# A change to a kernel

A Trainium2 kernel in raw Bass. Each change is traced through the code before it is run; then its result is given, and at the end why.

## The inputs

From the reference program:

~~~python
kernel_name = 'mk_adaln_ffn_d1_seqx_r4_936328'
_drawn_inputs = setup_inputs
def setup_inputs(seed: int=0):
    np.random.seed(seed)
    _w = jnp.asarray
    def _rec_inputs():
        import jax
        import jax.numpy as jnp
        _rk = jax.random.key(seed)
        x = -1.394e-06 + 0.9999 * jax.random.normal(jax.random.fold_in(_rk, 1), (16, 256, 512), jnp.float32)
        _lenS = 256 - jax.random.randint(jax.random.fold_in(_rk, 7), (16,), 0, max(1, 256 // 4) + 1, jnp.int32)
        _lenS2 = 256 - jax.random.randint(jax.random.fold_in(_rk, 8), (16,), 0, max(1, 256 // 4) + 1, jnp.int32)
        cond_2048 = -0.00499425 + 1.0058 * jax.random.normal(jax.random.fold_in(_rk, 11), (16, 512), jnp.float32)
        return (x, cond_2048)
    x, cond_2048 = _rec_inputs()
    def _L0_cond_setup():
        import jax, jax.numpy as jnp
        import numpy as np
        B, T, D = (16, 128, 512)
        key = jax.random.key(seed)
        k0, k1, k2, k3 = jax.random.split(key, 4)
        scale = 1.0 / np.sqrt(D)
        return {'initial_state': jax.random.normal(k0, (B, D), jnp.float32), 'inputs': jax.random.normal(k1, (B, T, D), jnp.float32), 'W_ih': jax.random.normal(k2, (D, 3 * D), jnp.float32) * scale, 'W_hh': jax.random.normal(k3, (D, 3 * D), jnp.float32) * scale, 'b_ih': jnp.zeros((3 * D,), jnp.float32), 'b_hh': jnp.zeros((3 * D,), jnp.float32)}
    _L0_cond_all = _L0_cond_setup()
    _L0_cond_in = {k: v for k, v in _L0_cond_all.items() if k in ('W_ih', 'W_hh', 'b_ih', 'b_hh')}
    del _L0_cond_all
    def _L0_ffn_setup():
        import jax, jax.numpy as jnp
        import numpy as np
        TOP_K = 2
        key = jax.random.key(seed)
        ks = jax.random.split(key, 5)
        B, T, D, E, H = (4, 512, 512, 8, 352)
        s = 1.0 / np.sqrt(D)
        sh = 1.0 / np.sqrt(H)
        return {'x': jax.random.normal(ks[0], (B, T, D), dtype=jnp.float32), 'Wg': jax.random.normal(ks[1], (E, D), dtype=jnp.float32) * s, 'W1': jax.random.normal(ks[2], (E, H, D), dtype=jnp.float32) * s, 'W2': jax.random.normal(ks[3], (E, H, D), dtype=jnp.float32) * s, 'W3': jax.random.normal(ks[4], (E, D, H), dtype=jnp.float32) * sh}
    _L0_ffn_all = _L0_ffn_setup()
    _L0_ffn_in = {k: v for k, v in _L0_ffn_all.items() if k in ('Wg', 'W1', 'W2', 'W3')}
    del _L0_ffn_all
    return {'x': x, 'cond_2048': cond_2048, 'L0_cond_W_ih': _L0_cond_in['W_ih'], 'L0_cond_W_hh': _L0_cond_in['W_hh'], 'L0_cond_b_ih': _L0_cond_in['b_ih'], 'L0_cond_b_hh': _L0_cond_in['b_hh'], 'L0_ffn_Wg': _L0_ffn_in['Wg'], 'L0_ffn_W1': _L0_ffn_in['W1'], 'L0_ffn_W2': _L0_ffn_in['W2'], 'L0_ffn_W3': _L0_ffn_in['W3']}
def setup_inputs(seed=0):
    import zlib
    import numpy as np
    out = dict(_drawn_inputs(seed))
    spreads = {'L0_cond_b_ih': (0.0, 0.1), 'L0_cond_b_hh': (0.0, 0.323)}
    factors = {'cond_2048': 3.616}
    for name, (base, spread) in spreads.items():
        noise = np.random.default_rng([zlib.crc32(name.encode()), seed]).standard_normal(out[name].shape)
        drawn = base * np.exp(spread * noise) if base else spread * noise
        out[name] = jnp.asarray(drawn.astype(out[name].dtype))
    for name, factor in factors.items():
        out[name] = (out[name] * factor).astype(out[name].dtype)
    return out
~~~

## The kernel

This version passes the check below. Lines that stand in the diff are not repeated here, as marked.

~~~python
from contextlib import ExitStack
import concourse.bass as bass
from concourse import mybir
F32 = mybir.dt.float32
F32R = mybir.dt.float32r
F16 = mybir.dt.float16
I32 = mybir.dt.int32
U32 = mybir.dt.uint32
ALU = mybir.AluOpType
ACT = mybir.ActivationFunctionType
AX_X = mybir.AxisListType.X
AX_XY = mybir.AxisListType.XY
RMAX = bass.bass_isa.ReduceOp.max
P = 128
def gru_moe_kernel(nc, x_feat, x_tok, h0_feat, w_hh, b_feat, w_gate, w_units, w_inproj, out):
    CHUNKS, _, K, TOK = x_feat.shape
    B = h0_feat.shape[2]
    D = K * P
# ... lines 19 to 46 stand in the diff
    FFN_OPS = 4
    with ExitStack() as ctx:
        def sb(name, shape, dt=F32):
            return ctx.enter_context(nc.sbuf_tensor(name, shape, dt))
        def ps(name, shape):
            return ctx.enter_context(nc.psum_tensor(name, shape, F32))
        def sem(name):
            return ctx.enter_context(nc.semaphore(name))
        ident = sb("ident", [P, P])
        iota_e = sb("iota_e", [P, E])
        zeros_r = sb("zeros_r", [P, P], F32R)
        whh = sb("whh", [P, 2, K, M * P], F16)
        bias = sb("bias", [P, 2, M])
        gi_bias = sb("gi_bias", [P, M])
        bhn = sb("bhn", [P, K, B])
        wg_raw = sb("wg_raw", [P, K, E])
        wg = sb("wg", [P, K, P], F32R)
        mags = sb("mags", [P, 8])
        spare = sb("spare", [P, 1])
        sc = sb("sc", [P, 8])
        h_now = sb("h_now", [P, 2, K, B])
        h_parts = sb("h_parts", [P, K, 2, B], F16)
        h_log = sb("h_log", [P, K, TOK])
        rz1 = sb("rz1", [P, 2 * K, B])
        rz = sb("rz", [P, 2 * K, B])
        rzs = sb("rzs", [P, 2 * K, B])
        hn1 = sb("hn1", [P, K, B])
        hn = sb("hn", [P, K, B])
        rh = sb("rh", [P, K, B])
        npre = sb("npre", [P, K, B])
        nt = sb("nt", [P, K, B])
        zh = sb("zh", [P, K, B])
        omz = sb("omz", [P, K, B])
        nmix = sb("nmix", [P, K, B])
        x_raw = sb("x_raw", [P, K, TOK])
        x_split = sb("x_split", [P, 2, K, TOK], F32R)
        wi_split = sb("wi_split", [P, 2, UCOLS], F32R)
        gi = sb("gi", [P, 2, M, TOK])
# ... lines 85 to 91 stand in the diff
        hid_split = sb("hid_split", [P, 2, 2, TOK], F32R)
        scT = sb("scT", [2 * E, TOK])
        score = sb("score", [P, TT, E])
        score1 = sb("score1", [P, TT, E])
        top = sb("top", [P, TT, 8])
        top_i = sb("top_i", [P, TT, 8], U32)
        top_f = sb("top_f", [P, TT, 8])
        gap = sb("gap", [P, TT])
        prob = sb("prob", [P, 2, TT])
        w_1 = sb("w_1", [P, TT, E])
        w_2 = sb("w_2", [P, TT, E])
        w_te = sb("w_te", [P, TT, E])
        wT = sb("wT", [E, TOK])
        w_exp = sb("w_exp", [P, 2, TOK])
        y_sb = sb("y_sb", [P, TT, D])
        w_dram = nc.dram_tensor("w_scratch", [E, TOK], F32, kind="Internal").ap()
        y_ps = ps("y_ps", [P, TT, 512])
        a_ps = ps("a_ps", [P, 512])
# ... lines 110 to 115 stand in the diff
        mag_ready = sem("mag_ready")
        gh_ready = sem("gh_ready")
        gru_ops = sem("gru_ops")
        sig_rz = sem("sig_rz")
        tanh_n = sem("tanh_n")
# ... lines 121 to 132 stand in the diff
        a_mm = sem("a_mm")
        b_mm = sem("b_mm")
        sig_a = sem("sig_a")
        ffn_ops = sem("ffn_ops")
        hid_hi = sem("hid_hi")
        f_hi = sem("f_hi")
        f_lo = sem("f_lo")
        score_mm = sem("score_mm")
        route_ops = sem("route_ops")
        score_T = sem("score_T")
        probs = sem("probs")
        w_T = sem("w_T")
        wT_out = sem("wT_out")
        w_loaded = [sem("w_even_loaded"), sem("w_odd_loaded")]
        y_read = sem("y_read")
        xres_loaded = sem("xres_loaded")
        stored = sem("stored")
# ... lines 150 to 165 stand in the diff
                group(CHUNKS - 1, g, True, False, True)
            finish(CHUNKS - 1)
            start(CHUNKS, False, True)
            with eng.Fori(0, GROUPS) as g:
                group(CHUNKS, g, False, False, True)
            finish(CHUNKS)
        def step_no(c, g, s):
# ... lines 173 to 183 stand in the diff
                eng.wait_ge(const_ready, 2)
            else:
                nc.vector.memset(spare[:], 0.0)
        block = ctx.enter_context(nc.Block())
        @block.sync
        def _(sp):
            sp.dma_start(whh_raw[:], w_hh).then_inc(loaded, 16)
# ... lines 191 to 226 stand in the diff
            pool.wait_ge(const_ready, 1)
            nc.gpsimd.affine_select(out=ident[:], in_=ident[:], compare_op=ALU.not_equal, fill=1.0,
                                    base=0, pattern=[[-1, P]], channel_multiplier=1
                                    ).then_inc(const_ready, 1)
            pool.wait_ge(const_ready, 2)
            pool.wait_ge(setup, 3)
            nc.gpsimd.partition_all_reduce(mags[:, 4:5], mags[:, 2:3], P, RMAX).then_inc(mag_ready, 1)
            nc.gpsimd.partition_all_reduce(mags[:, 5:6], mags[:, 3:4], P, RMAX).then_inc(mag_ready, 1)
            for f in range(CHUNKS):
                if f:
                    pool.wait_ge(stored, 16 * f)
                pool.dma_start(y_sb[:], x_tok[bass.ds(f * TOK, TOK), :].rearrange(
                    "(t p) d -> p t d", p=P)).then_inc(xres_loaded, 16)
                pool.wait_ge(route_ops, N_ROUTE * (f + 1))
                if f:
                    for e in range(2):
                        pool.wait_ge(w_loaded[e], 16 * (E // 2) * f)
# ... lines 244 to 306 stand in the diff
                            nc.scalar.activation(sig[:], a_ps[:], ACT.Sigmoid, scale=scale(SC_IH)
                                                 ).then_inc(sig_a, 1)
                            if i + 1 < UG:
                                split_wu(c, g, i + 1)
# ... lines 311 to 321 stand in the diff
            def chain(ins):
                done[0] += 1
                ins.then_inc(setup, 1)
# ... lines 325 to 330 stand in the diff
            chain(V.tensor_scalar(mags[:, 3:4], mags[:, 3:4], 1.0, None, ALU.max))
            dve.wait_ge(mag_ready, 2)
            chain(V.tensor_scalar(mags[:, 4:6], mags[:, 4:6], 2.0 ** -40, None, ALU.max))
            chain(V.tensor_scalar(sc[:, SC_PW:SC_PH + 1].bitcast(I32), mags[:, 4:6].bitcast(I32),
                                  0x7F800000, None, ALU.bitwise_and))
            chain(V.tensor_scalar(sc[:, SC_W:SC_H + 1].bitcast(I32), sc[:, SC_PW:SC_PH + 1].bitcast(I32),
                                  -1.0, float((127 + 14 + 127) << 23), ALU.mult, ALU.add))
            chain(V.tensor_scalar(sc[:, SC_IH:SC_IH + 1], scale(SC_PH), 2.0 ** -14, None, ALU.mult))
            chain(V.tensor_scalar(sc[:, SC_INV:SC_INV + 1], scale(SC_PW), 2.0 ** -14, scale(SC_IH),
                                  ALU.mult, ALU.mult))
            chain(V.tensor_scalar(sc[:, SC_NH:SC_NH + 1], scale(SC_H), -1.0, None, ALU.mult))
            chain(V.tensor_scalar(whh[:, 0], whh_raw[:], scale(SC_W), None, ALU.mult))
            chain(V.scalar_tensor_tensor(out=whh[:, 1], in0=whh_raw[:], scalar=scale(SC_W),
                                         in1=whh[:, 0], op0=ALU.mult, op1=ALU.subtract))
            chain(V.tensor_scalar(h_now[:, 0], h_now[:, 1], scale(SC_H), None, ALU.mult))
            chain(V.tensor_copy(h_parts[:, :, 0], h_now[:, 0]))
            chain(V.tensor_tensor(h_parts[:, :, 1], h_now[:, 0], h_parts[:, :, 0], ALU.subtract))
            chain(V.tensor_copy(gi_bias[:], bias[:, 0]))
            chain(V.tensor_tensor(gi_bias[:, 0:2 * K], bias[:, 0, 0:2 * K], bias[:, 1, 0:2 * K], ALU.add))
            chain(V.tensor_copy(bhn[:], bias[:, 1, 2 * K:M].unsqueeze(2).to_broadcast([P, K, B])))
            chain(V.memset(zeros_r[:].bitcast(F32), 0.0))
            for k in range(K):
                V.tensor_copy(wg[:, k], zeros_r[:].bitcast(F32))
            for e in range(E):
                chain(V.memset(iota_e[:, e:e + 1], float(e)))
# ... lines 356 to 375 stand in the diff
                    ins.then_inc(route_ops, 1)
                    n[0] += 1
# ... lines 378 to 386 stand in the diff
                settle(nc.vector)
                for t in range(TT):
                    op(V.max(top[:, t], score[:, t]), t == TT - 1)
                settle(nc.vector)
                for t in range(TT):
# ... lines 392 to 397 stand in the diff
                                       ALU.is_equal, ALU.mult), False)
                for t in range(TT):
                    op(V.tensor_scalar(w_2[:, t], iota_e[:], top_f[:, t, 1:2], prob[:, 1, t:t + 1],
                                       ALU.is_equal, ALU.mult), t == TT - 1)
# ... lines 402 to 419 stand in the diff
                at = g * (GS * B) + s * B
# ... lines 421 to 431 stand in the diff
                after(RZ_A)
                op(V.scalar_tensor_tensor(out=rz[:], in0=gh_ps[:, 0:2 * K, 1, :], scalar=inv,
                                          in1=rz1[:], op0=ALU.mult, op1=ALU.add))
                op(V.scalar_tensor_tensor(out=hn1[:], in0=gh_ps[:, 2 * K:M, 0, :], scalar=inv,
                                          in1=bhn[:], op0=ALU.mult, op1=ALU.add))
                after(HN_A)
                op(V.scalar_tensor_tensor(out=hn[:], in0=gh_ps[:, 2 * K:M, 1, :], scalar=inv,
                                          in1=hn1[:], op0=ALU.mult, op1=ALU.add))
                after(HN_B)
                dve.wait_ge(sig_rz, t + 1)
                op(V.tensor_tensor(rh[:], rzs[:, 0:K], hn[:], ALU.mult))
                after(R_HN)
                op(V.tensor_tensor(npre[:], rh[:], gi_c[:, 2 * K:M], ALU.add))
                op(V.tensor_tensor(zh[:], rzs[:, K:2 * K], h_now[:, now], ALU.mult))
                op(V.tensor_scalar(omz[:], rzs[:, K:2 * K], scale(SC_NH), scale(SC_H), ALU.mult, ALU.add))
                after(ONE_Z)
                dve.wait_ge(tanh_n, t + 1)
                op(V.tensor_tensor(nmix[:], nt[:], omz[:], ALU.mult))
                after(N_MIX)
                op(V.tensor_tensor(h_now[:, new], nmix[:], zh[:], ALU.add))
                after(H_NEW)
                op(V.tensor_copy(h_parts[:, :, 0], h_now[:, new]))
                after(H_HI)
# ... lines 455 to 490 stand in the diff
                                            ).then_inc(ffn_ops, 1)
            def finish(c):
                f = c - 1
                dve.wait_ge(wu_used, SPLITS + UNITS * (f + 1))
# ... lines 495 to 509 stand in the diff
                            mm = pe.matmul(gh_ps[:, m].rearrange("p a b -> p (a b)"),
                                           whh[:, part, k, m * P:(m + 1) * P],
# ... lines 512 to 535 stand in the diff
                        mm = pe.matmul(dst[:], wu_split[:, u % SPLITS, a, col + k * P:col + (k + 1) * P],
                                       f_split[:, b, k], start=(i == 0 and k == 0),
                                       stop=(i == 2 and k == K - 1))
                mm.then_inc(signal, 1)
            def down(c, g, u):
                n = unit_no(c, g, u)
                pe.wait_ge(ffn_ops, FFN_OPS * (n + 1) + HID_LO)
                for t in range(TT):
                    for a, b in PARTS:
                        mm = pe.matmul(y_ps[:, t], hid_split[:, u % 2, a, t * P:(t + 1) * P],
# ... lines 546 to 591 stand in the diff
    import concourse.bacc as bacc
    from concourse import mybir as mb
    from concourse.bass_utils import run_bass_kernel_spmd
    x = np.asarray(x)
# ... lines 596 to 620 stand in the diff
        "x_feat": x_feat,
        "x_tok": x_tok,
        "h0_feat": feat(np.asarray(cond_2048).T),
        "w_hh": feat(np.asarray(L0_cond_W_hh)),
        "b_feat": b_feat,
        "w_gate": feat(np.asarray(L0_ffn_Wg).T),
# ... lines 627 to 633 stand in the diff
    gru_moe_kernel(nc, *args, y)
    r = run_bass_kernel_spmd(nc, [{f"in_{n}": a for n, a in arrays.items()}], core_ids=[0])
    return np.ascontiguousarray(r.results[0]["out_y"].reshape(T, B, D).transpose(1, 0, 2))
~~~

## The check

Each version is built for the chip and then run in the instruction-level simulator with its race detector on. The run must end, and the outputs must be finite and agree with the reference within bounds. A version can fail by a data race, a semaphore race, a deadlock, NaN or inf, wrong values, a read of memory that it has not written, or a refusal by the build. The simulator fills memory that was never written with NaN and refuses most reads of bytes that still belong to an earlier tile.

## Change 1, to the kernel above

~~~diff
--- before.py
+++ after.py
@@ -19,28 +19,35 @@
     M = 3 * K
     E = w_gate.shape[2]
     UNITS = w_units.shape[0]
-    PER_E = UNITS // E
-    GROUPS = w_inproj.shape[0]
+    GROUPS = 2
     STEPS = TOK // B
     GS = STEPS // GROUPS
     UG = UNITS // GROUPS
-    MG = M // GROUPS
+    EG = E // GROUPS
+    HE = UNITS * P // E
+    WI = w_inproj.shape[0]
+    MW = M // WI
+    assert WI == 2 + GROUPS and UG * P == EG * HE
     TT = TOK // P
     W1, W2, W3 = 0, K * P, 2 * K * P
     UCOLS = 3 * K * P
     SPLITS = 3
-    assert UG % SPLITS == 0 and UG % 2 == 0 and MG * K * P == UCOLS
-    BLOCKS = [
-        [("A", 0), ("B", 0), ("G", 0)],
-        [("A", 1), ("B", 1), ("Y", 0)],
-        [("A", 2), ("B", 2)],
-        [("Y", 1), ("A", 3), ("B", 3)],
-        [("G", 1), ("Y", 2), ("A", 4)],
-        [("B", 4), ("Y", 3)],
-        [("A", 5), ("B", 5), ("Y", 4)],
-        [("G", 2), ("Y", 5)],
-    ]
-    assert GS == len(BLOCKS)
+    assert MW * K * P == UCOLS and UG % 2 == 1 and EG % 2 == 0
+    order = []
+    for u in range(UG):
+        order += [("A", u), ("B", u)] + [("Y", u - 1)] * (u > 0)
+        order += [("G", (u - 3) // 3)] * (u in (3, 6))
+    order += [("G", MW - 1), ("Y", UG - 1)]
+    BLOCKS = [order[len(order) * s // GS:len(order) * (s + 1) // GS] for s in range(GS)]
+    def experts_of(u):
+        rows = []
+        for e in range(u * P // HE, ((u + 1) * P - 1) // HE + 1):
+            r0, r1 = max(0, e * HE - u * P), min(P, (e + 1) * HE - u * P)
+            if r0 == 32 and r1 > 64:
+                rows.append((e, r0, 64))
+                r0 = 64
+            rows.append((e, r0, r1))
+        return rows
     (RZ_A, RZ_B, HN_A, HN_B, R_HN, N_PRE, Z_H, ONE_Z, N_MIX, H_NEW, H_HI, H_LO, H_LOG) = range(1, 14)
     GRU_OPS = 13
     (SILU, GATED, WEIGHTED, HID_LO) = range(1, 5)
@@ -85,7 +92,7 @@
         assert M * TOK == K * M * P
         whh_raw = gi[:, 1].rearrange("p a b -> p (a b)").rearrange("p (k m) -> p k m", k=K)
         f_split = sb("f_split", [P, 2, K, TOK], F32R)
-        w_raw = sb("w_raw", [P, UCOLS])
+        w_raw = sb("w_raw", [P, 2, UCOLS])
         wu_split = sb("wu_split", [P, SPLITS, 2, UCOLS], F32R)
         sig = sb("sig", [P, TOK])
         hid = sb("hid", [P, TOK])
@@ -110,6 +117,7 @@
         b_ps = ps("b_ps", [P, 512])
         gh_ps = ps("gh_ps", [P, M, 2, B])
         misc_ps = ps("misc_ps", [P, 512])
+        GI_BANKS = (misc_ps, b_ps, misc_ps)
         loaded = sem("loaded")
         const_ready = sem("const_ready")
         setup = sem("setup")
@@ -121,12 +129,12 @@
         x_loaded = sem("x_loaded")
         x_hi = sem("x_hi")
         x_lo = sem("x_lo")
-        wi_loaded = sem("wi_loaded")
+        wi_loaded = [sem("wi_loaded_0"), sem("wi_loaded_1")]
         wi_hi = sem("wi_hi")
         wi_lo = sem("wi_lo")
         gi_mm = sem("gi_mm")
         gi_ready = sem("gi_ready")
-        wu_loaded = sem("wu_loaded")
+        wu_loaded = [sem("wu_loaded_0"), sem("wu_loaded_1")]
         wu_hi = sem("wu_hi")
         wu_lo = sem("wu_lo")
         wu_used = sem("wu_used")
@@ -150,16 +158,21 @@
         SC_W, SC_H, SC_INV, SC_IH, SC_NH, SC_PW, SC_PH = range(7)
         def scale(i):
             return sc[:, i:i + 1]
-        def walk(eng, start, group, finish):
+        def walk(eng, prep, start, group, finish):
+            prep(0, False)
+            start(-1, True, False)
             with eng.Fori(0, GROUPS) as g:
                 group(-1, g, False, True, False)
+            prep(1, False)
             start(0, True, False)
             with eng.Fori(0, GROUPS) as g:
                 group(0, g, True, True, False)
+            prep(2, False)
             with eng.Fori(1, CHUNKS - 1) as c:
                 start(c, True, True)
                 with eng.Fori(0, GROUPS) as g:
                     group(c, g, True, True, True)
+                prep(c + 2, True)
                 finish(c)
             start(CHUNKS - 1, False, True)
             with eng.Fori(0, GROUPS) as g:
@@ -173,11 +186,15 @@
             return c * STEPS + g * GS + s
         def unit_no(c, g, u):
             return (c - 1) * UNITS + g * UG + u
-        def piece_no(c, g, j):
-            return (c + 1) * M + g * MG + j
-        def group_no(c, g):
-            return (c + 1) * GROUPS + g
+        def wi_no(c, p):
+            return (c + 1) * WI + p
+        def gate_no(c, p, j):
+            return (c + 1) * M + p * MW + j
+        CREDIT = 1
+        def prev_in_ring(n, u):
+            return n - SPLITS if u >= SPLITS else n - u - (UG - u) % SPLITS - ((UG - u) % SPLITS == 0) * SPLITS
         N_ROUTE = 6 + 2 * TT + 3 * TT
+        GAP = 5 + 2 * TT
         N_SETUP = 20 + E
         def settle(eng):
             if eng is nc.sync:
@@ -191,36 +208,38 @@
             sp.dma_start(h_now[:, 1], h0_feat).then_inc(loaded, 16)
             sp.dma_start(bias[:], b_feat).then_inc(loaded, 16)
             sp.dma_start(wg_raw[:], w_gate).then_inc(loaded, 16)
-            def load_x(n):
+            def prep(n, ffn):
                 settle(nc.sync)
-                sp.wait_ge(x_lo, n)
-                sp.dma_start(x_raw[:], x_feat[bass.ds(n, 1)].rearrange("o p k t -> (o p) k t")
+                sp.wait_ge(x_lo, n + CREDIT)
+                sp.dma_start(x_raw[:], x_feat[bass.ds(n % CHUNKS, 1)].rearrange("o p k t -> (o p) k t")
                              ).then_inc(x_loaded, 16)
+                load_wi(wi_no(n - 1, 0), 0, 0, wi_no(n - 1, 0), (n - 2) * UNITS - 1 if ffn else None)
+            def load_wi(w, row, slot, wi_split_no, units):
+                settle(nc.sync)
+                sp.wait_ge(wi_lo, wi_split_no + CREDIT)
+                if units is not None:
+                    settle(nc.sync)
+                    sp.wait_ge(wu_lo, units + 1 + CREDIT)
+                sp.dma_start(w_raw[:, slot], w_inproj[bass.ds(row, 1)].rearrange("o p n -> (o p) n")
+                             ).then_inc(wi_loaded[slot], 16)
             def start(c, proj, ffn):
                 if proj:
-                    load_x(c + 1)
+                    load_wi(wi_no(c, 1), 1, 1, wi_no(c, 0), unit_no(c, 0, 0) if ffn else None)
             def group(c, g, rec, proj, ffn):
                 if proj:
-                    settle(nc.sync)
-                    sp.wait_ge(wi_lo, group_no(c, g))
-                    if ffn:
-                        settle(nc.sync)
-                        sp.wait_ge(wu_lo, unit_no(c, g, 0))
-                    sp.dma_start(w_raw[:], w_inproj[bass.ds(g, 1)].rearrange("o p n -> (o p) n")
-                                 ).then_inc(wi_loaded, 16)
+                    load_wi(wi_no(c, 2 + g), 2 + g, 0, wi_no(c, 1 + g), unit_no(c, g, 0) - 1 if ffn else None)
                 if ffn:
                     for u in range(UG):
                         n = unit_no(c, g, u)
                         settle(nc.sync)
-                        sp.wait_ge(wu_lo, n)
-                        if proj and u == 0:
+                        sp.wait_ge(wu_lo, n + (u == 0) + CREDIT)
+                        if proj and u < 2:
                             settle(nc.sync)
-                            sp.wait_ge(wi_lo, group_no(c, g) + 1)
-                        sp.dma_start(w_raw[:],
+                            sp.wait_ge(wi_lo, wi_no(c, 2 + g) + u + CREDIT)
+                        sp.dma_start(w_raw[:, (u + 1) % 2],
                                      w_units[bass.ds(g * UG + u, 1)].rearrange("o p n -> (o p) n")
-                                     ).then_inc(wu_loaded, 16)
-            load_x(0)
-            walk(sp, start, group, lambda c: None)
+                                     ).then_inc(wu_loaded[(u + 1) % 2], 16)
+            walk(sp, prep, start, group, lambda c: None)
         @block.gpsimd
         def _(pool):
             nc.gpsimd.memset(ident[:], 0.0).then_inc(const_ready, 1)
@@ -244,63 +263,69 @@
                 pool.dma_start(w_dram, wT[:]).then_inc(wT_out, 16)
                 pool.wait_ge(wT_out, 16 * (f + 1))
                 for e in range(E):
-                    n = f * UNITS + (e - 1) * PER_E
-                    if e == 0:
-                        pool.wait_ge(ffn_ops, FFN_OPS * (f * UNITS + 1))
-                    if e > 1:
-                        pool.wait_ge(ffn_ops, FFN_OPS * (n + 1))
+                    last = UNITS * f - 1 if e < 2 else UNITS * f + ((e - 1) * HE - 1) // P
+                    pool.wait_ge(ffn_ops, FFN_OPS * (last + 1) + WEIGHTED)
                     pool.dma_start(w_exp[:, e % 2], w_dram[e:e + 1, :].to_broadcast([P, TOK])
                                    ).then_inc(w_loaded[e % 2], 16)
-                pool.wait_ge(y_read, TT * (f + 1))
+                pool.wait_ge(y_read, TT * (f + 1) + CREDIT)
                 pool.dma_start(out[bass.ds(f * TOK, TOK), :].rearrange("(t p) d -> p t d", p=P),
                                y_sb[:]).then_inc(stored, 16)
             pool.wait_ge(stored, 16 * CHUNKS)
         @block.scalar
         def _(act):
+            def prep(n, ffn):
+                act.wait_ge(x_loaded, 16 * (n + 1))
+                act.wait_ge(gi_mm, M * n + CREDIT)
+                nc.scalar.copy(x_split[:, 0], x_raw[:]).then_inc(x_hi, 1)
+                split_wi(n - 1, 0, 0)
+            def split_wi(c, p, slot):
+                there = c + 2 if slot else (c + 1) * (WI - 1) + (p - 1 if not isinstance(p, int) or p else 0) + 1
+                act.wait_ge(wi_loaded[slot], 16 * there)
+                act.wait_ge(gi_mm, gate_no(c, p, 0) + CREDIT)
+                nc.scalar.copy(wi_split[:, 0], w_raw[:, slot]).then_inc(wi_hi, 1)
+            def split_wu(c, g, u):
+                n = unit_no(c, g, u)
+                there = ((c - 1) * GROUPS + g) * ((UG + (u + 1) % 2) // 2) + u // 2 + 1
+                act.wait_ge(wu_loaded[(u + 1) % 2], 16 * there)
+                act.wait_ge(wu_used, prev_in_ring(n, u) + 1 + SPLITS)
+                nc.scalar.copy(wu_split[:, u % SPLITS, 0], w_raw[:, (u + 1) % 2]).then_inc(wu_hi, 1)
+            def take_gi(c, p, j, src):
+                act.wait_ge(gi_mm, gate_no(c, p, j) + 1 + CREDIT)
+                m = p * MW + j
+                nc.scalar.activation(gi[:, bass.ds((c + 1) % 2, 1), bass.ds(m, 1), :], src[:], ACT.Identity,
+                                     bias=gi_bias[:, bass.ds(m, 1)]).then_inc(gi_ready, 1)
             def start(c, proj, ffn):
-                if proj:
-                    split_x(c + 1)
                 if ffn:
                     f = c - 1
-                    act.wait_ge(gru_ops, GRU_OPS * STEPS * c)
-                    act.wait_ge(b_mm, UNITS * f)
+                    act.wait_ge(gru_ops, GRU_OPS * STEPS * c + CREDIT)
+                    act.wait_ge(b_mm, UNITS * f + CREDIT)
                     nc.scalar.copy(f_split[:, 0], h_log[:]).then_inc(f_hi, 1)
-                    act.wait_ge(route_ops, (N_ROUTE) * f + N_ROUTE - 3 * TT - 1)
+                if proj:
+                    for j in range(MW):
+                        take_gi(c, 0, j, GI_BANKS[j])
+                    split_wi(c, 1, 1)
+                if ffn:
+                    act.wait_ge(route_ops, N_ROUTE * f + GAP)
                     nc.scalar.activation(prob[:, 0], gap[:], ACT.Sigmoid).then_inc(probs, 1)
                     nc.scalar.activation(prob[:, 1], gap[:], ACT.Sigmoid, scale=-1.0).then_inc(probs, 1)
-            def split_x(n):
-                act.wait_ge(x_loaded, 16 * (n + 1))
-                act.wait_ge(gi_mm, M * n)
-                nc.scalar.copy(x_split[:, 0], x_raw[:]).then_inc(x_hi, 1)
-            def split_wi(c, g):
-                act.wait_ge(wi_loaded, 16 * (group_no(c, g) + 1))
-                act.wait_ge(gi_mm, piece_no(c, g, 0))
-                nc.scalar.copy(wi_split[:, 0], w_raw[:]).then_inc(wi_hi, 1)
-            def split_wu(c, g, u):
-                n = unit_no(c, g, u)
-                act.wait_ge(wu_loaded, 16 * (n + 1))
-                act.wait_ge(wu_used, n + 1)
-                nc.scalar.copy(wu_split[:, u % SPLITS, 0], w_raw[:]).then_inc(wu_hi, 1)
+                if proj:
+                    for j in range(MW):
+                        take_gi(c, 1, j, GI_BANKS[j])
             def group(c, g, rec, proj, ffn):
-                if proj:
-                    split_wi(c, g)
                 if ffn:
                     split_wu(c, g, 0)
+                if proj:
+                    split_wi(c, 2 + g, 0)
                 for s in range(GS):
                     if rec:
                         t = step_no(c, g, s)
-                        act.wait_ge(gru_ops, GRU_OPS * t + RZ_B)
+                        act.wait_ge(gru_ops, GRU_OPS * t + RZ_B + CREDIT)
                         nc.scalar.activation(rzs[:], rz[:], ACT.Sigmoid).then_inc(sig_rz, 1)
-                        act.wait_ge(gru_ops, GRU_OPS * t + N_PRE)
+                        act.wait_ge(gru_ops, GRU_OPS * t + N_PRE + CREDIT)
                         nc.scalar.activation(nt[:], npre[:], ACT.Tanh).then_inc(tanh_n, 1)
                     for kind, i in BLOCKS[s]:
                         if kind == "G" and proj:
-                            n = piece_no(c, g, i)
-                            act.wait_ge(gi_mm, n + 1)
-                            nc.scalar.activation(gi[:, bass.ds((c + 1) % 2, 1), bass.ds(g * MG + i, 1), :],
-                                                 misc_ps[:], ACT.Identity,
-                                                 bias=gi_bias[:, bass.ds(g * MG + i, 1)]
-                                                 ).then_inc(gi_ready, 1)
+                            take_gi(c, 2 + g, i, misc_ps)
                         if kind == "A" and ffn:
                             n = unit_no(c, g, i)
                             act.wait_ge(a_mm, n + 1)
@@ -311,11 +336,11 @@
                         if kind == "B" and ffn:
                             n = unit_no(c, g, i)
                             act.wait_ge(ffn_ops, FFN_OPS * (n + 1) + WEIGHTED)
-                            act.wait_ge(wu_used, n + 2)
+                            act.wait_ge(wu_used, n + SPLITS - (1 if i else 0))
                             nc.scalar.copy(hid_split[:, i % 2, 0], hid[:]).then_inc(hid_hi, 1)
+            act.sem_inc(gi_ready, CREDIT)
             act.wait_ge(setup, N_SETUP)
-            split_x(0)
-            walk(act, start, group, lambda c: None)
+            walk(act, prep, start, group, lambda c: None)
         @block.vector
         def _(dve):
             done = [0]
@@ -325,6 +350,9 @@
                 dve.wait_ge(setup, done[0])
             V = nc.vector
             dve.sem_inc(ffn_ops, FFN_OPS)
+            dve.sem_inc(wu_lo, 1 + CREDIT)
+            for credited in (x_lo, wi_lo, gru_ops, y_read):
+                dve.sem_inc(credited, CREDIT)
             dve.wait_ge(loaded, 64)
             chain(V.tensor_reduce(mags[:, 2:3], whh_raw[:], AX_XY, ALU.max, apply_absolute_value=True))
             chain(V.tensor_reduce(mags[:, 3:4], h_now[:, 1], AX_XY, ALU.max, apply_absolute_value=True))
@@ -356,20 +384,22 @@
             chain(V.tensor_copy(wg[:, :, 0:E], wg_raw[:]))
             chain(V.tensor_tensor(wg[:, :, E:2 * E], wg_raw[:], wg[:, :, 0:E].bitcast(F32), ALU.subtract))
             assert done[0] == N_SETUP, done[0]
-            def split_x(n):
+            def prep(n, ffn):
                 dve.wait_ge(x_hi, n + 1)
                 V.tensor_tensor(x_split[:, 1], x_raw[:], x_split[:, 0].bitcast(F32), ALU.subtract
                                 ).then_inc(x_lo, 1)
-            def split_wi(c, g):
-                dve.wait_ge(wi_hi, group_no(c, g) + 1)
-                V.tensor_tensor(wi_split[:, 1], w_raw[:], wi_split[:, 0].bitcast(F32), ALU.subtract
+                split_wi(n - 1, 0, 0)
+            def split_wi(c, p, slot):
+                dve.wait_ge(wi_hi, wi_no(c, p) + 1)
+                V.tensor_tensor(wi_split[:, 1], w_raw[:, slot], wi_split[:, 0].bitcast(F32), ALU.subtract
                                 ).then_inc(wi_lo, 1)
             def split_wu(c, g, u):
                 dve.wait_ge(wu_hi, unit_no(c, g, u) + 1)
-                V.tensor_tensor(wu_split[:, u % SPLITS, 1], w_raw[:],
+                V.tensor_tensor(wu_split[:, u % SPLITS, 1], w_raw[:, (u + 1) % 2],
                                 wu_split[:, u % SPLITS, 0].bitcast(F32), ALU.subtract
                                 ).then_inc(wu_lo, 1)
-            def route(f):
+            def route(c, proj):
+                f = c - 1
                 base = N_ROUTE * f
                 n = [0]
                 def op(ins, wait=True):
@@ -378,9 +408,11 @@
                     if wait:
                         dve.wait_ge(route_ops, base + n[0])
                 dve.wait_ge(score_mm, f + 1)
-                op(V.tensor_copy(scT[:], misc_ps[0:2 * E, :]), False)
+                op(V.tensor_copy(scT[:], a_ps[0:2 * E, :]), False)
+                if proj:
+                    split_wi(c, 1, 1)
                 dve.wait_ge(score_T, f + 1)
-                halves = misc_ps[:, 0:TT * 2 * E].rearrange("p (t e) -> p t e", t=TT)
+                halves = b_ps[:, 0:TT * 2 * E].rearrange("p (t e) -> p t e", t=TT)
                 op(V.tensor_scalar(score1[:], halves[:, :, 0:E], scale(SC_IH), None, ALU.mult))
                 op(V.scalar_tensor_tensor(out=score[:], in0=halves[:, :, E:2 * E], scalar=scale(SC_IH),
                                           in1=score1[:], op0=ALU.mult, op1=ALU.add))
@@ -392,6 +424,7 @@
                     op(V.max_index(top_i[:, t], top[:, t], score[:, t]), t == TT - 1)
                 op(V.tensor_copy(top_f[:], top_i[:]))
                 op(V.tensor_tensor(gap[:], top[:, :, 0], top[:, :, 1], ALU.subtract))
+                assert n[0] == GAP
                 dve.wait_ge(probs, 2 * (f + 1))
                 for t in range(TT):
                     op(V.tensor_scalar(w_1[:, t], iota_e[:], top_f[:, t, 0:1], prob[:, 0, t:t + 1],
@@ -402,18 +435,17 @@
                 for t in range(TT):
                     op(V.tensor_tensor(w_te[:, t], w_1[:, t], w_2[:, t], ALU.add), False)
                 dve.wait_ge(w_T, f + 1)
-                dve.wait_ge(wT_out, 16 * f)
-                op(V.tensor_copy(wT[:], misc_ps[0:E, :]), False)
+                dve.wait_ge(xres_loaded, 16 * c)
+                op(V.tensor_copy(wT[:], a_ps[0:E, :]), False)
                 assert n[0] == N_ROUTE, n[0]
             def start(c, proj, ffn):
-                if proj:
-                    split_x(c + 1)
-                if ffn:
-                    f = c - 1
-                    dve.wait_ge(f_hi, f + 1)
+                if ffn:
+                    dve.wait_ge(f_hi, c)
                     V.tensor_tensor(f_split[:, 1], h_log[:], f_split[:, 0].bitcast(F32), ALU.subtract
                                     ).then_inc(f_lo, 1)
-                    route(f)
+                    route(c, proj)
+                elif proj:
+                    split_wi(c, 1, 1)
             def gru_step(c, g, s):
                 t = step_no(c, g, s)
                 now, new = s % 2, (s + 1) % 2
@@ -421,11 +453,11 @@
                 gi_c = gi[:, bass.ds(c % 2, 1), :, bass.ds(at, B)].rearrange("p o m b -> p (o m) b")
                 inv = scale(SC_INV)
                 def after(k):
-                    dve.wait_ge(gru_ops, GRU_OPS * t + k)
+                    dve.wait_ge(gru_ops, GRU_OPS * t + k + CREDIT)
                 def op(ins):
                     ins.then_inc(gru_ops, 1)
                 if s == 0:
-                    dve.wait_ge(gi_ready, M * (c + 1))
+                    dve.wait_ge(gi_ready, M * (c + 1) + CREDIT)
                 dve.wait_ge(gh_ready, t + 1)
                 op(V.scalar_tensor_tensor(out=rz1[:], in0=gh_ps[:, 0:2 * K, 0, :], scalar=inv,
                                           in1=gi_c[:, 0:2 * K], op0=ALU.mult, op1=ALU.add))
@@ -455,36 +487,37 @@
                 op(V.tensor_tensor(h_parts[:, :, 1], h_now[:, new], h_parts[:, :, 0], ALU.subtract))
                 op(V.tensor_copy(h_log[:, :, bass.ds(at, B)], h_now[:, new]))
             def group(c, g, rec, proj, ffn):
-                if proj:
-                    split_wi(c, g)
                 if ffn:
                     split_wu(c, g, 0)
+                if proj:
+                    split_wi(c, 2 + g, 0)
                 for s in range(GS):
                     if rec:
                         gru_step(c, g, s)
                     for kind, i in BLOCKS[s] if ffn else []:
                         n = unit_no(c, g, i)
+                        at = FFN_OPS * (n + 1)
                         if kind == "A":
                             dve.wait_ge(sig_a, n + 1)
-                            dve.wait_ge(ffn_ops, FFN_OPS * (n + 1))
+                            dve.wait_ge(ffn_ops, at)
                             V.scalar_tensor_tensor(out=hid[:], in0=a_ps[:], scalar=scale(SC_IH),
                                                    in1=sig[:], op0=ALU.mult, op1=ALU.mult
                                                    ).then_inc(ffn_ops, 1)
-                            if i + 1 < UG:
-                                split_wu(c, g, i + 1)
                         if kind == "B":
-                            at = FFN_OPS * (n + 1)
-                            dve.wait_ge(b_mm, n + 1)
+                            dve.wait_ge(b_mm, n + 1 + CREDIT)
                             dve.wait_ge(ffn_ops, at + SILU)
                             V.scalar_tensor_tensor(out=hid[:], in0=b_ps[:], scalar=scale(SC_IH),
                                                    in1=hid[:], op0=ALU.mult, op1=ALU.mult
                                                    ).then_inc(ffn_ops, 1)
-                            e = i // PER_E
-                            if i % PER_E == 0:
-                                dve.wait_ge(w_loaded[e], 16 * ((c - 1) * (E // 2) + g + 1))
-                            dve.wait_ge(ffn_ops, at + GATED)
-                            V.tensor_tensor(hid[:], hid[:], w_exp[:, e],
-                                            ALU.mult).then_inc(ffn_ops, 1)
+                            for e, r0, r1 in experts_of(i):
+                                if e * HE >= i * P:
+                                    dve.wait_ge(w_loaded[e % 2], 16 * ((c - 1) * (E // 2) + g * (EG // 2) + e // 2 + 1))
+                                if r0 == 0:
+                                    dve.wait_ge(ffn_ops, at + GATED)
+                                ins = V.tensor_tensor(hid[r0:r1], hid[r0:r1], w_exp[r0:r1, e % 2], ALU.mult)
+                            ins.then_inc(ffn_ops, 1)
+                            if i + 1 < UG:
+                                split_wu(c, g, i + 1)
                             dve.wait_ge(hid_hi, n + 1)
                             V.tensor_tensor(hid_split[:, i % 2, 1], hid[:],
                                             hid_split[:, i % 2, 0].bitcast(F32), ALU.subtract
@@ -495,15 +528,16 @@
                 dve.wait_ge(xres_loaded, 16 * (f + 1))
                 for t in range(TT):
                     V.tensor_tensor(y_sb[:, t], y_ps[:, t], y_sb[:, t], ALU.add).then_inc(y_read, 1)
-            split_x(0)
-            walk(dve, start, group, finish)
+            walk(dve, prep, start, group, finish)
         @block.tensor
         def _(pe):
             PARTS = ((0, 0), (0, 1), (1, 0))
             pe.sem_inc(wu_used, SPLITS)
+            for credited in (gi_mm, b_mm):
+                pe.sem_inc(credited, CREDIT)
             def recur(c, g, s):
                 t = step_no(c, g, s)
-                pe.wait_ge(gru_ops, GRU_OPS * t)
+                pe.wait_ge(gru_ops, GRU_OPS * t + CREDIT)
                 for m in range(M):
                     for k in range(K):
                         for part in range(2):
@@ -512,24 +546,27 @@
                                            h_parts[:, k].rearrange("p a b -> p (a b)"),
                                            start=(k == 0 and part == 0), stop=(k == K - 1 and part == 1))
                 mm.then_inc(gh_ready, 1)
-            def project(c, g, j):
-                n = piece_no(c, g, j)
+            def project(c, p, j, dst, before):
                 if j == 0:
-                    pe.wait_ge(x_lo, c + 2)
-                    pe.wait_ge(wi_lo, group_no(c, g) + 1)
-                pe.wait_ge(gi_ready, n)
+                    pe.wait_ge(x_lo, c + 2 + CREDIT)
+                    pe.wait_ge(wi_lo, wi_no(c, p) + 1 + CREDIT)
+                pe.wait_ge(gi_ready, gate_no(c, p, j) + 1 - before + CREDIT)
                 for i, (a, b) in enumerate(PARTS):
                     for k in range(K):
-                        mm = pe.matmul(misc_ps[:], wi_split[:, a, (j * K + k) * P:(j * K + k + 1) * P],
+                        mm = pe.matmul(dst[:], wi_split[:, a, (j * K + k) * P:(j * K + k + 1) * P],
                                        x_split[:, b, k], start=(i == 0 and k == 0),
                                        stop=(i == 2 and k == K - 1))
                 mm.then_inc(gi_mm, 1)
-            def up(c, g, u, dst, col, signal):
+            def up(c, g, u, dst, col, signal, proj):
                 n = unit_no(c, g, u)
                 if signal is a_mm:
-                    pe.wait_ge(wu_lo, n + 1)
+                    if u == 0:
+                        pe.wait_ge(route_ops, N_ROUTE * c)
+                    pe.wait_ge(wu_lo, n + 2 + CREDIT)
                     pe.wait_ge(ffn_ops, FFN_OPS * n + SILU)
                 else:
+                    if u == 0 and proj:
+                        pe.wait_ge(gi_ready, gate_no(c, 1, 2) + CREDIT)
                     pe.wait_ge(ffn_ops, FFN_OPS * n + GATED)
                 for i, (a, b) in enumerate(PARTS):
                     for k in range(K):
@@ -546,46 +583,66 @@
                                        wu_split[:, u % SPLITS, b, W3:W3 + D],
                                        start=False, stop=True, skip_group_check=True)
                 mm.then_inc(wu_used, 1)
-            def start(c, proj, ffn):
-                if not ffn:
-                    return
-                f = c - 1
-                pe.wait_ge(y_read, TT * f)
-                for t in range(TT):
-                    pe.matmul(y_ps[:, t], zeros_r[:], wg[:].rearrange("p k n -> p (k n)"), start=True, stop=True,
-                              skip_group_check=True)
+            def scores(f):
                 pe.wait_ge(f_lo, f + 1)
-                pe.wait_ge(gi_ready, M * (c + 1) if not isinstance(c, int) or c < CHUNKS else M * CHUNKS)
+                pe.wait_ge(ffn_ops, FFN_OPS * (UNITS * f + 1))
                 for b in range(2):
                     for k in range(K):
-                        mm = pe.matmul(misc_ps[:], wg[:, k], f_split[:, b, k],
+                        mm = pe.matmul(a_ps[:], wg[:, k], f_split[:, b, k],
                                        start=(b == 0 and k == 0), stop=(b == 1 and k == K - 1))
                 mm.then_inc(score_mm, 1)
                 pe.wait_ge(route_ops, N_ROUTE * f + 1)
                 for t in range(TT):
-                    mm = pe.matmul(misc_ps[:, t * 2 * E:(t + 1) * 2 * E], scT[:, t * P:(t + 1) * P],
-                                      ident[0:2 * E, 0:2 * E])
+                    mm = pe.matmul(b_ps[:, t * 2 * E:(t + 1) * 2 * E], scT[:, t * P:(t + 1) * P],
+                                   ident[0:2 * E, 0:2 * E])
                 mm.then_inc(score_T, 1)
+            def clear_y(f):
+                pe.wait_ge(y_read, TT * f + CREDIT)
+                for t in range(TT):
+                    pe.matmul(y_ps[:, t], zeros_r[:], wg[:].rearrange("p k n -> p (k n)"), start=True, stop=True,
+                              skip_group_check=True)
+            def weights_T(f):
                 pe.wait_ge(route_ops, N_ROUTE * (f + 1) - 1)
                 for t in range(TT):
-                    mm = pe.matmul(misc_ps[0:E, t * P:(t + 1) * P], w_te[:, t], ident[:])
+                    mm = pe.matmul(a_ps[0:E, t * P:(t + 1) * P], w_te[:, t], ident[:])
                 mm.then_inc(w_T, 1)
+            def start(c, proj, ffn):
+                if proj:
+                    project(c, 0, 0, GI_BANKS[0], 1)
+                    if ffn:
+                        pe.wait_ge(ffn_ops, FFN_OPS * (UNITS * (c - 1) + 1))
+                    project(c, 0, 1, GI_BANKS[1], 2)
+                    project(c, 0, 2, GI_BANKS[2], 2)
+                if ffn:
+                    if proj:
+                        pe.wait_ge(gi_ready, gate_no(c, 0, 2) + CREDIT)
+                    scores(c - 1)
+                    clear_y(c - 1)
+                if proj:
+                    project(c, 1, 0, GI_BANKS[0], 1)
+                    if ffn:
+                        pe.wait_ge(route_ops, N_ROUTE * (c - 1) + 4)
+                    project(c, 1, 1, GI_BANKS[1], 2)
+                if ffn:
+                    weights_T(c - 1)
+                if proj:
+                    project(c, 1, 2, GI_BANKS[2], 2)
             def group(c, g, rec, proj, ffn):
                 for s in range(GS):
                     if rec:
                         recur(c, g, s)
                     for kind, i in BLOCKS[s]:
                         if kind == "G" and proj:
-                            project(c, g, i)
+                            project(c, 2 + g, i, misc_ps, 1)
                         elif kind == "A" and ffn:
-                            up(c, g, i, a_ps, W1, a_mm)
+                            up(c, g, i, a_ps, W1, a_mm, proj)
                         elif kind == "B" and ffn:
-                            up(c, g, i, b_ps, W2, b_mm)
+                            up(c, g, i, b_ps, W2, b_mm, proj)
                         elif kind == "Y" and ffn:
                             down(c, g, i)
             pe.wait_ge(setup, N_SETUP)
             pe.wait_ge(const_ready, 2)
-            walk(pe, start, group, lambda c: None)
+            walk(pe, lambda n, ffn: None, start, group, lambda c: None)
 def kernel(x, cond_2048, L0_cond_W_ih, L0_cond_W_hh, L0_cond_b_ih, L0_cond_b_hh,
            L0_ffn_Wg, L0_ffn_W1, L0_ffn_W2, L0_ffn_W3):
     import numpy as np
@@ -596,25 +653,20 @@
     B, T, D = x.shape
     K, M = D // P, 3 * D // P
     E, H, _ = np.asarray(L0_ffn_W1).shape
-    STEPS, GROUPS = 32, 4
+    STEPS, WI = 32, 4
     CHUNKS, TOK = T // STEPS, STEPS * B
-    HP = -(-H // P)
     x_tok = np.ascontiguousarray(x.transpose(1, 0, 2)).reshape(T * B, D)
     x_feat = np.ascontiguousarray(x_tok.reshape(CHUNKS, TOK, K, P).transpose(0, 3, 2, 1))
     def feat(w):
         return np.ascontiguousarray(w.reshape(K, P, -1).transpose(1, 0, 2))
-    def padded(w):
-        out = np.zeros((E, HP * P, D), w.dtype)
-        out[:, :H] = w
-        return out.reshape(E * HP, P, D)
-    w1, w2 = padded(np.asarray(L0_ffn_W1)), padded(np.asarray(L0_ffn_W2))
-    w3 = padded(np.asarray(L0_ffn_W3).transpose(0, 2, 1))
+    w1, w2 = np.asarray(L0_ffn_W1).reshape(E * H, D), np.asarray(L0_ffn_W2).reshape(E * H, D)
+    w3 = np.asarray(L0_ffn_W3).transpose(0, 2, 1).reshape(-1, P, D)
     def up_unit(w):
         return w.reshape(-1, P, K, P).transpose(0, 3, 2, 1).reshape(-1, P, K * P)
     w_units = np.ascontiguousarray(np.concatenate([up_unit(w1), up_unit(w2), w3], axis=2))
     w_ih = np.asarray(L0_cond_W_ih)
     w_inproj = np.ascontiguousarray(
-        w_ih.reshape(K, P, GROUPS, M // GROUPS, P).transpose(2, 1, 3, 0, 4)).reshape(GROUPS, P, -1)
+        w_ih.reshape(K, P, WI, M // WI, P).transpose(2, 1, 3, 0, 4)).reshape(WI, P, -1)
     b_feat = np.ascontiguousarray(
         np.stack([np.asarray(L0_cond_b_ih), np.asarray(L0_cond_b_hh)]).reshape(2, M, P).transpose(2, 0, 1))
     arrays = {
@@ -627,7 +679,7 @@
         "w_units": w_units,
         "w_inproj": w_inproj,
     }
-    nc = bacc.Bacc("TRN2", target_bir_lowering=False, num_devices=1, dynamic_dma_scratch_size=8192)
+    nc = bacc.Bacc("TRN2", target_bir_lowering=False, num_devices=1, dynamic_dma_scratch_size=4096)
     args = [nc.dram_tensor(f"in_{n}", a.shape, mb.dt.from_np(a.dtype), kind="ExternalInput").ap()
             for n, a in arrays.items()]
     y = nc.dram_tensor("out_y", (T * B, D), mb.dt.float32, kind="ExternalOutput").ap()
~~~

### Trace

1. Hunks in order.
 - Constants: `GROUPS = 2`, so GS=16, UG=11, EG=4, HE=352, WI=4, MW=3, TT=4, K=4, M=12, E=8, UNITS=22, TOK=512, 8 chunks. New `order`, `BLOCKS`, `experts_of`.
 - `w_raw` gets two slots of 1536 fp32 columns.
 - `GI_BANKS` spreads projection output over `misc_ps` and `b_ps`.
 - `wi_loaded` and `wu_loaded` become one semaphore per slot.
 - `walk` gains `prep`; `wi_no`, `gate_no`, `CREDIT`, `prev_in_ring`, `GAP` are added.
 - Sync: `prep`, `load_wi`, `start`, `group` reload both slots.
 - Gpsimd: `w_exp` reload waits, `y_read` credit.
 - Scalar: x, wi and wu splits, `take_gi`, hid copy waits.
 - Vector: credits, splits, route on `a_ps`/`b_ps`, partition-sliced weighting.
 - Tensor: `project` with a bank and a distance, `scores`, `clear_y`, `weights_T`.
 - Host: unpadded units, WI=4, scratch 4096.

2. Space, in bytes per partition. Large buffers: whh 24576, x_raw 8192, x_split 16384, wi_split 12288, gi 49152, f_split 16384, w_raw 12288, wu_split 36864, h_log 8192, sig and hid 4096, hid_split 8192, scT and wT 4096, w_exp 4096, y_sb 8192, wg 2048: 215040. The small ones (ident, zeros_r, h_now, the GRU temporaries, routing tiles) come to about 7076. The sum of 222116 plus 4096 of scratch is 226212, below the 229376 that the Trainium skill gives for a partition. It fits.

3. Do the partition slices start legally? 352 is 2*128+96, so expert boundaries inside units fall on 96, 64 and 32. The pieces are 0:96, 96:128, 0:64, 64:128, 0:32, then 32:64 and 64:128 through the `r0 == 32` split. Both inputs and the output of each multiply start on the same partition, so no quadrant mismatch arises. The multiplies touch disjoint rows, and the increment is on the last one; the following reader also waits for `hid_hi`, which comes after WEIGHTED. This closes for the operand shapes.

4. Ring of `wu_split`. Slots for u=0..10 are 0,1,2,...,0,1. `prev_in_ring` gives n-2 for u=0 (u=9 of the previous group), n-2 for u=1 (u=10), n-5 for u=2 (u=8), otherwise n-3. With 3 initial credits the wait `prev_in_ring(n, u) + 1 + SPLITS` means that unit's `down` is done. First trip: values 2, 3 and 1, all met by the credits. Closed.

5. `hid_split[i % 2]`: at i=0 the previous user is u=10, also slot 0; the wait `n + SPLITS` is n+3, so units through n-1 are down. At i=2 it is n+2, so units through n-2. In `order`, Y0 precedes A2, so no cycle forms here.

6. PSUM banks. `a_ps`: `scores` waits until all earlier units are through; the first A waits for `N_ROUTE * c`. `b_ps`: p=0, j=1 waits for all units; `scores` waits for `gate_no(c, 0, 2) + CREDIT`, so j=1 has been taken; p=1, j=1 waits for route op 4, past the reads at ops 2 and 3; the first B waits for `gate_no(c, 1, 2) + CREDIT`, so the b_ps piece of p=1 has been taken. `misc_ps`: j=2 with distance 2 follows the taking of j=0. Closed. Route count: 13 at GAP, then 4+4+4+1 gives 26 = `N_ROUTE`.

7. Slots of `w_raw`. Part p=1 goes to slot 1; p=0, 2, 3 go to slot 0. `wi_lo` starts at 1, so value v means v-1 parts split. The group load is `load_wi(wi_no(c, 2 + g), 2 + g, 0, wi_no(c, 1 + g), ...)`, waiting for `wi_lo` at least `wi_split_no + CREDIT`.
 - c=-1, prep: slot 0, p=0, waits 1.
 - start: slot 1, p=1, waits 1.
 - g=0: slot 0, p=2, waits wi_no(-1,1)+1 = 2: p=0 split. Correct.
 - g=1: slot 0, p=3, waits wi_no(-1,2)+1 = 3: p=0 and p=1 split. Slot 0 now holds p=2. Does anything hold this load until p=2 is split? That would need 4.

8. Search for another order. `units` is None because `ffn` is False for c=-1. `settle(nc.sync)` waits only for `const_ready`, a setup count. The unit loop of g=0, whose u=1 wait `wi_no(c, 2 + g) + u + CREDIT` would demand p=2, is under `if ffn` and does not run. Nothing on sync waits for `wi_loaded[0]`. The loop trip for g=1 therefore starts with only the value 3 required. In full trips (c from 1 to 6) the u=1 wait of g=0 gives wi_no(c,2)+2, which covers p=2, so those trips are sound.

9. When is p=2 read? Scalar issues, in `start(-1)`, the takes of p=0, `split_wi(c, 1, 1)`, then the three takes of p=1, and only then in `group` `split_wi(c, 2, 0)`, which waits for `gi_mm` at gate_no(-1,2,0)+1 = 7, six pieces finished. Vector raises `wi_lo` to 3 right after p=1 is split, before any p=1 matmul can start, since `project` waits for that `wi_lo`. So sync may issue the p=3 DMA three pieces of matmul work before scalar copies p=2 from the same bytes. Vector's subtraction reads `w_raw[:, slot]` later still.

10. Both the write after the p=2 DMA (no wait on its completion) and the write against the scalar and vector reads of p=2 are unordered. The Trainium skill's DMA page says that two DMAs are ordered only by a completion semaphore, so the queue does not repair this. c=0 repeats it: `wi_lo` needs wi_no(0,2)+1 = 7 for p=3, where p=2 done would be 8.

11. Side effect: both transfers increment `wi_loaded[0]`, and scalar's wait for 32 could in principle be met with p=3's increments included. In data terms, p=2's gates would probably receive p=3's weights, giving wrong values. Both follow from the same missing order.

12. Remaining places, briefly. Slot 0 in `prep(c + 2, True)` waits for c*22-1 units split, which covers u=9, the last in slot 0. `start` waits for all units, covering u=10 in slot 1. The `w_exp` reload for e=2 waits for unit (352-1)//128=2, the last to use e=0. These hold.

13. The missing order is met in the very first chunk's projection, and nothing later precedes it. The detector should see the p=3 DMA writing slot 0 of `w_raw` against p=2's write and reads. The semaphore overlap and the wrong weights follow after that access. The forecast is a data race.

Verdict before the run: it fails with a data race (chance of passing: 4 in 100).

### Result

The version failed with a data race.

~~~text
RaceCondition: Single-core race (core 0)
WRITE(w_raw) without proper synchronization with prior op WRITE(w_raw) that updates wi_loaded_0 to 32, but this WRITE only waited on wi_loaded_0 >= 16. Both are SDMA packets (numbered per (queue, engine) ring, over the whole run, in the order their producers registered them): prior is packets on HWDGE queue of SP (qSPDynamicHW) engines 0,1,2,3,4,5,6,7,8,9,10,11,12,13,14,15 (#7 on engine 0); current is packets on HWDGE queue of SP (qSPDynamicHW) engines 0,1,2,3,4,5,6,7,8,9,10,11,12,13,14,15 (#8 on engine 0): same ring (engine 0), but no packet from #7 up to (not including) #8 carries DMB or WB, [cut]
Prior Instruction I-78 :  SP DMACopy out=[dt.float32@w_raw_set:[[3072, 128], [1, 1536]], R64[SP_bcreg0_lo:SP_bcreg0_hi]] in=[dt.float32@in_w_inproj_set:R[SP_tmp_76][[1536, 128], [1, 1536]], R64[SP_bcreg0_lo:SP_bcreg0_hi]] queue=qSPDynamicHW mode=Copy oob_is_err=True cce_op=AluOpType.bypass single_packet=False ant_dge_precooked=True  update:S[wi_loaded_0]+=16
Current Instruction I-78 :  SP DMACopy out=[dt.float32@w_raw_set:[[3072, 128], [1, 1536]], R64[SP_bcreg0_lo:SP_bcreg0_hi]] in=[dt.float32@in_w_inproj_set:R[SP_tmp_76][[1536, 128], [1, 1536]], R64[SP_bcreg0_lo:SP_bcreg0_hi]] queue=qSPDynamicHW mode=Copy oob_is_err=True cce_op=AluOpType.bypass single_packet=False ant_dge_precooked=True  update:S[wi_loaded_0]+=16
~~~

## Trying a fix

Step 10 found it: the part-3 write (#8) waits only for `wi_loaded_0` at 16, while part 2 (#7) brings 32. The group load must wait for part 2's split. A like slip: without `proj`, unit 1 overwrites slot 0 regardless of `prep(8)`, so that wait is mended too.

~~~diff
--- before.py
+++ after.py
@@ -228,5 +228,5 @@
             def group(c, g, rec, proj, ffn):
                 if proj:
-                    load_wi(wi_no(c, 2 + g), 2 + g, 0, wi_no(c, 1 + g), unit_no(c, g, 0) - 1 if ffn else None)
+                    load_wi(wi_no(c, 2 + g), 2 + g, 0, wi_no(c, 2 + g), unit_no(c, g, 0) - 1 if ffn else None)
                 if ffn:
                     for u in range(UG):
@@ -234,7 +234,7 @@
                         settle(nc.sync)
                         sp.wait_ge(wu_lo, n + (u == 0) + CREDIT)
-                        if proj and u < 2:
+                        if u < 2:
                             settle(nc.sync)
-                            sp.wait_ge(wi_lo, wi_no(c, 2 + g) + u + CREDIT)
+                            sp.wait_ge(wi_lo, (wi_no(c, 2 + g) + u if proj else wi_no(CHUNKS - 1, 1)) + CREDIT)
                         sp.dma_start(w_raw[:, (u + 1) % 2],
                                      w_units[bass.ds(g * UG + u, 1)].rearrange("o p n -> (o p) n")
~~~

Part 3 now waits for `wi_lo` at 4 in the first chunk, which means part 2 is split. Part 2 also waits for part 1, whose load precedes it and whose split needs no later load, so no cycle forms. Without `proj` the wait is 34: 32 parts, the spare part of `prep(8)` and the credit, all delivered. No space changes. The risk is a further fault on a path that the first race stopped. Chance of passing: 82 in 100.

The patched version passed the check.

The patched version was not run on a chip. The patch cures the fault and orders more than slot 0 needs: at g=0 part 2's load also waits for part 1's slot-1 split, and without `proj` u=0, whose load goes to slot 1, waits for the slot-0 split of `prep(8)` too. No run tested the second hunk alone. The part-3 load itself waits on `wi_lo`; the 16 that the message names comes through it from scalar's wait before the split of part 0.

## Why change 1 failed

A reload of a slot has to be ordered after the last load of that same slot and after its readers. A shared ring does not give the first order, by the message and the Trainium skill's DMA page. Before the change one buffer took every load, and `sp.wait_ge(wi_lo, group_no(c, g))` required every earlier group to be split. A chip is harmed too: p=3's weights can land before p=2 is split.

The trace in hindsight. Step 7 decided it, with the 3 waited for against the 4 needed; steps 8 to 10 closed the alternatives. The result settles that the pair of DMA writes is reported first, as step 13 forecast; the wrong weights of step 11 were not shown by a run. Step 12 left out one place: the slot-0 load of u=1 in chunk 7, where `if proj and u < 2` skips the `wi_lo` wait although the last `prep` has just loaded slot 0. The patched version adds that wait. The message says nothing of it.

To carry over. When one staging buffer becomes several slots, recount each reload's wait against the last load of that same slot and its readers, not against a fixed number of loads back: here parts 2 and 3 follow each other in slot 0. Recount it for every trip, also where a conditional block that also waited is skipped and after a prefetch past the last chunk.
